# A change to a kernel

A Trainium2 kernel in raw Bass. Each change is traced through the code before it is run; then its result is given, and at the end why.

## The inputs

From the reference program:

~~~python
kernel_name = 'mk_metaformer_d4_conv_nchw384_r4_38385e'
~~~

The reference program's inputs, by name, type and shape:

~~~text
x: float32 [16, 96, 16, 16]
L0_conv_w_large: float32 [96, 1, 13, 13]
L0_conv_w_small: float32 [96, 1, 3, 3]
L0_conv_g_l: float32 [96]
L0_conv_b_l: float32 [96]
L0_conv_m_l: float32 [96]
L0_conv_v_l: float32 [96]
L0_conv_g_s: float32 [96]
L0_conv_b_s: float32 [96]
L0_conv_m_s: float32 [96]
L0_conv_v_s: float32 [96]
L0_conv_g_i: float32 [96]
L0_conv_b_i: float32 [96]
L0_conv_m_i: float32 [96]
L0_conv_v_i: float32 [96]
L0_ffn_gate_w: float32 [96, 4]
L0_ffn_gate_b: float32 [4]
L0_ffn_w1: float32 [4, 96, 384]
L0_ffn_b1: float32 [4, 384]
L0_ffn_w2: float32 [4, 384, 96]
L0_ffn_b2: float32 [4, 96]
L1_conv_Wq: float32 [96, 24]
L1_conv_q_scale: float32 [96]
L1_conv_q_bias: float32 [96]
L1_conv_Wk: float32 [96, 96]
L1_conv_k_scale: float32 [96]
L1_conv_k_bias: float32 [96]
L1_conv_Wv: float32 [192, 96]
L1_conv_v_scale: float32 [192]
L1_conv_v_bias: float32 [192]
L1_conv_Wp: float32 [24, 192]
L1_conv_p_scale: float32 [24]
L1_conv_p_bias: float32 [24]
L1_conv_Wo: float32 [96, 24]
L1_conv_o_scale: float32 [96]
L1_conv_o_bias: float32 [96]
L1_ffn_gate_w: float32 [96, 4]
L1_ffn_gate_b: float32 [4]
L1_ffn_w1: float32 [4, 96, 384]
L1_ffn_b1: float32 [4, 384]
L1_ffn_w2: float32 [4, 384, 96]
L1_ffn_b2: float32 [4, 96]
L2_conv_w_v: float32 [96, 1, 3, 3]
L2_conv_b_v: float32 [96]
L2_conv_w_q: float32 [96, 1, 3, 3]
L2_conv_b_q: float32 [96]
L2_conv_w_k: float32 [96, 1, 3, 3]
L2_conv_b_k: float32 [96]
L2_conv_w_off1: float32 [96, 1, 3, 3]
L2_conv_b_off1: float32 [96]
L2_conv_ln_g: float32 [96]
L2_conv_ln_b: float32 [96]
L2_conv_w_off2: float32 [2, 96]
L2_conv_w_out: float32 [96, 96]
L2_ffn_gate_w: float32 [96, 4]
L2_ffn_gate_b: float32 [4]
L2_ffn_w1: float32 [4, 96, 384]
L2_ffn_b1: float32 [4, 384]
L2_ffn_w2: float32 [4, 384, 96]
L2_ffn_b2: float32 [4, 96]
L3_conv_wq_dw: float32 [96, 1, 3, 3]
L3_conv_wq_bn_g: float32 [96]
L3_conv_wq_bn_b: float32 [96]
L3_conv_wq_bn_m: float32 [96]
L3_conv_wq_bn_v: float32 [96]
L3_conv_wq_pw: float32 [128, 96]
L3_conv_wkv_dw: float32 [96, 1, 3, 3]
L3_conv_wkv_bn_g: float32 [96]
L3_conv_wkv_bn_b: float32 [96]
L3_conv_wkv_bn_m: float32 [96]
L3_conv_wkv_bn_v: float32 [96]
L3_conv_wkv_pw: float32 [256, 96]
L3_conv_wo: float32 [96, 128]
L3_conv_bo: float32 [96]
L3_ffn_W1: float32 [384, 96]
L3_ffn_b1: float32 [384]
L3_ffn_W2: float32 [96, 384]
L3_ffn_b2: float32 [96]
~~~

## The kernel

This version passes the check below. Parts that the changes do not touch are left out, as marked.

~~~python
from contextlib import ExitStack
import numpy as np
import concourse.bass as bass
from concourse import mybir
F32 = mybir.dt.float32
F32R = mybir.dt.float32r
ALU = mybir.AluOpType
ACT = mybir.ActivationFunctionType
AX = mybir.AxisListType
P = 128
C = 96
CB = C + 1
NI = 16
SIDE = 16
PIX = SIDE * SIDE
NT = NI * PIX // P
HALF = C // 2
KL, KS = 13, 3
GC = P // SIDE
NG = C // GC
NE, HID = 4, 4 * C
# ... lines 22 to 24 left out
HEADS, KD, DH = 6, 16, 32
DS = C // 4
SG = HEADS // 2
# ... lines 28 to 31 left out
BN_EPS = 1e-5
def wait(eng, sem, count):
    if isinstance(count, int) and count <= 0:
        return
    eng.wait_ge(sem, count)
class Chain:
    def __init__(self, eng, sem, start=0):
        self.eng, self.sem, self.start, self.n = eng, sem, start, 0
    def sync(self, ins):
        ins.then_inc(self.sem, 1)
        self.n += 1
        self.eng.wait_ge(self.sem, self.start + self.n)
def stay_awake(pe, bank, ident, count):
    for _ in range(count):
        pe.matmul(bank[:, 0:P], ident[:, :], ident[:, :], start=True, stop=True)
def layernorm_stats(dve, chain, tiles, stats, mean, var, eps, rows=P):
    n = len(tiles)
    for j, tile in enumerate(tiles):
        last = dve.bn_stats(stats[0:rows, j, :], tile)
# ... lines 51 to 58 left out
def layernorm_apply(dve, chain, tiles, outs, stats, mean, rstd, rows=P):
# ... lines 60 to 64 left out
        last = dve.tensor_scalar(out, tile, mean[0:rows, j:j + 1], rstd[0:rows, j:j + 1],
                                 ALU.subtract, ALU.mult)
    return last
class Scope:
    def __init__(self, nc, ctx, tag):
        self.nc, self.ctx, self.tag = nc, ctx, tag
    def sb(self, name, shape, dtype=F32):
        return self.ctx.enter_context(self.nc.sbuf_tensor(f"{self.tag}_{name}", shape, dtype))
    def psum(self, name, shape):
        return self.ctx.enter_context(self.nc.psum_tensor(f"{self.tag}_{name}", shape, F32))
    def sem(self, name):
        return self.nc.alloc_semaphore(name=f"{self.tag}_{name}")
QUANT = ("l3_w1", "l3_w2")
# ... lines 78 to 84 stand in the diff
def load_weights(sp, T, A):
    load_expert_weights(sp, T, A, 0)
    for name in QUANT:
        sp.dma_start(T[name][tuple(slice(None) for _ in T[name].shape)], A[name]).then_inc(T["quant_in"], 16)
def load_late(sp, T, A, lo, hi):
# ... lines 90 to 96 stand in the diff
    def __init__(self, s, T, bank):
        self.T, self.bank = T, bank
        self.w1, self.w2 = T["l3_w1"], T["l3_w2"]
        self.w2f = self.w2[:, :, :].rearrange("p k c -> p (k c)")
        self.ones = s.sb("ones", [P, P])
# ... lines 102 to 104 left out
        self.rs_done, self.mu_in, self.centred, self.signs = (
            s.sem(n) for n in ("rs_done", "mu_in", "centred", "signs"))
# ... lines 107 to 109 left out
        T, rs, mu = self.T, self.rs, self.mu
# ... lines 111 to 151 left out
def l0_conv(nc, T, A):
    with ExitStack() as ctx:
# ... lines 154 to 158 left out
        xn = s.sb("xn", [P, 2, C, SIDE])
# ... lines 160 to 163 left out
        bn = s.sb("bn", [P, 4, 3, NG])
        inv = s.sb("inv", [P, 3, NG])
        shift = s.sb("shift", [P, 3, NG])
# ... lines 167 to 169 left out
        mhalf = s.sb("mhalf", [P, 3 * NG])
        stats = s.sb("stats", [P, NT, 6])
        mean = s.sb("mean", [P, NT])
        var = s.sb("var", [P, NT])
        rstd = s.sb("rstd", [P, NT])
        conv = s.sb("conv", [P, 2, PIX])
        back = x0[:, :, :].rearrange("p (h x) c -> p h x c", h=2)
        tp = [s.psum(f"tp{i}", [P, 512]) for i in range(2)]
# ... lines 178 to 187 left out
        dve_step, band_done, full_done, last_done, xn_done = (s.sem(n) for n in
            ("dve_step", "band_done", "full_done", "last_done", "xn_done"))
        shifted = [s.sem(f"shifted{n}") for n in range(2)]
        turned, xt_done, conv_done, conv_out, back_done, back_out = (s.sem(n) for n in
            ("turned", "xt_done", "conv_done", "conv_out", "back_done", "back_out"))
        work = WeightWork(s, T, tp[0])
        F = T["front"].begin(s, T, 0, front_tp, None)
        block = ctx.enter_context(nc.Block())
# ... lines 196 to 202 left out
        def _(sp):
            for h in range(2):
                half = slice(h * SIDE, (h + 1) * SIDE)
                sp.dma_start(x0[:, half, :], A["x_rows"][:, half, :]).then_inc(x0_in[h], 16)
            sp.dma_start(T["ident"][:, :], A["ident"]).then_inc(ident_in, 16)
            sp.wait_ge(w_in, 64)
            load_weights(sp, T, A)
            flat = xt[:, :, :, :].rearrange("p g i r -> p (g i r)")
            each, size, count = 2 * NI * (SIDE + 1), len(LATE), NG - TWICE
            sp.wait_ge(pads, 2)
            for n in range(count):
                g = TWICE + n
                sp.wait_ge(xt_done, g + 1)
                sp.dma_start(flat[UPPER, each * g:each * (g + 1) - 1], flat[LOWER, each * g + 1:each * (g + 1)]
                             ).then_inc(shifted[n % 2], 16)
                load_late(sp, T, A, size * n // count, size * (n + 1) // count)
# ... lines 219 to 255 left out
            def tokens_out(g):
                act.wait_ge(turned, g + 1)
                image = tp[g % 2][:, :].rearrange("p (a i r) -> p (a i) r", a=2, r=SIDE)
                x = xt[:, 2 * g:2 * g + 2, :, :].rearrange("p a i r -> p (a i) r")
                last = act.activation(x[LOWER, :, 1:SIDE + 1], image[LOWER, :, :], ACT.Copy)
                if g < TWICE:
                    last = act.activation(x[UPPER, :, 0:SIDE], image[UPPER, :, :], ACT.Copy)
                last.then_inc(xt_done, 1)
# ... lines 264 to 398 left out
            def turn(g):
                pe.wait_ge(xn_done, next(c for c in range(len(CHUNKS)) if CHUNKS[c] >= GC * (g + 1)))
                if g >= 2:
                    pe.wait_ge(xt_done, g - 1)
                for a in range(2):
                    for h in range(2):
                        x = xn[:, h, GC * g + HC * a:GC * g + HC * (a + 1), :].rearrange("p c x -> p (c x)")
                        for rows in (LOWER, UPPER) if g < TWICE else (LOWER,):
                            last = pe.matmul(tp[g % 2][rows, (2 * a + h) * P:(2 * a + h + 1) * P], x, ident[:, :],
                                             start=True, stop=True)
                last.then_inc(turned, 1)
# ... lines 410 to 457 left out
    half = slice(h * NT // 2, (h + 1) * NT // 2)
    rows = T["scratch"][h * (NI // 2) * PIX:(h + 1) * (NI // 2) * PIX, :]
# ... lines 460 to 478 left out
        last = dve.tensor_tensor(ge[:, d - 1, :, 0:NE - d], prob[:, :, 0:NE - d], prob[:, :, d:NE], ALU.is_ge)
# ... lines 480 to 482 left out
        last = dve.tensor_tensor(rank[:, :, d:NE], rank[:, :, d:NE], ahead, ALU.add)
# ... lines 484 to 498 left out
        self.xn = s.sb("xn", [P, GT, C])
# ... lines 500 to 502 left out
        self.stats = s.sb("stats", [P, GT, 6])
        self.mean, self.var, self.rstd, self.mhalf, self.smax = (s.sb(n, [P, GT]) for n in
                                                                 ("mean", "var", "rstd", "mhalf", "smax"))
# ... lines 506 to 510 left out
        self.T, self.tp, self.gp = T, tp, gp
        self.w1, _, self.gw, _ = T["moe"][layer]
# ... lines 513 to 515 left out
            s.sem(f"front_{n}") for n in ("consts", "var_done", "rstd_done", "xn_done", "turned", "xt_done", "xl_done", "w_high",
                                          "w_low", "gates_in", "gates_read", "logit_done", "exp_done"))
# ... lines 518 to 579 left out
    d, m, v, st = N.diff[:, part], N.mean[:, part], N.var[:, part], N.stats[:, part, :]
# ... lines 581 to 587 left out
class SecondFront:
# ... lines 589 to 594 left out
        self.xn = s.sb("xn", [P, 2, 2, P])
# ... lines 596 to 599 left out
        self.stats = s.sb("stats", [P, NT, 6])
        self.diff, self.mean, self.var, self.rstd, self.mhalf = (s.sb(n, [P, NT]) for n in
                                                                 ("diff", "mean", "var", "rstd", "mhalf"))
    def begin(self, s, T, tp, bank):
        self.T, self.tp, self.bank = T, tp, bank
        (self.consts, self.var_done, self.rstd_done, self.xn_in, self.xn_done, self.turned, self.x_high, self.xl_done,
         self.w_high, self.w2_in, self.scaled, self.step) = (
            s.sem(f"next_{n}") for n in ("consts", "var_done", "rstd_done", "xn_in", "xn_done", "turned", "x_high",
                                         "xl_done", "w_high", "w2_in", "scaled", "step"))
        return self
    def pool_weights(self, pool):
        T, xn = self.T, self.xn
        wpt, sp_ = T["l1_wpt"], T["l1_sp"]
        chain = Chain(pool, self.consts)
# ... lines 614 to 620 left out
        T = self.T
        wqk, wv, wx, wo = T["l1_wqk"], T["l1_wv"], T["l1_wx"], T["l1_wo"]
# ... lines 623 to 630 left out
        xn, xi, xs, xl = self.xn, self.xi, self.xs, self.xl
# ... lines 632 to 656 left out
        wx, wqk, bank = self.T["l1_wx"], self.T["l1_wqk"], self.bank
# ... lines 658 to 670 left out
    def pe_weights(self, pe):
        wpt, wo, bank = self.T["l1_wpt"], self.T["l1_wo"], self.bank
# ... lines 673 to 686 left out
class ThirdFront:
    def __init__(self, nc, ctx):
        s = Scope(nc, ctx, "third")
        self.wst = s.sb("wst", [C, 3, SG * KS, DH])
        self.st = s.sb("st", [C, 2, SG, 2 * PAD, PAD])
        self.xn = s.sb("xn", [P, 2, 4, C])
        self.xp = s.sb("xp", [C, 2, 2 * PAD, PAD])
        self.stats = s.sb("stats", [P, NT, 6])
        self.diff, self.mean, self.var, self.rstd, self.mhalf = (s.sb(n, [P, NT]) for n in
                                                                 ("diff", "mean", "var", "rstd", "mhalf"))
    def begin(self, s, T, tp, bank):
        self.T, self.tp = T, tp
        self.consts, self.var_done, self.rstd_done, self.xn_done, self.turned, self.padded, self.step = (
            s.sem(f"next_{n}") for n in ("consts", "var_done", "rstd_done", "xn_done", "turned", "padded", "step"))
        return self
    def make_taps(self, eng, w):
        shape = [C, SG * KS, DH]
        return eng.tensor_tensor(self.wst[:, w, :, :], self.T["l2_unit"][:, :].unsqueeze(1).broadcast_to(shape),
                                 self.T["l2_stap"][:, w, :].unsqueeze(2).broadcast_to(shape), ALU.mult)
    def stack(self, sp, p, stacked):
        for g in range(SG):
            for r in range(KS):
                sp.dma_start(self.st[DH * r:DH * (r + 1), p % 2, g, 0:PAD + SIDE, :],
                             self.xp[DH * g:DH * (g + 1), p % 2, r:r + PAD + SIDE, :]).then_inc(stacked, 16)
    def sp_tokens(self, sp):
        sp.wait_ge(self.padded, 1)
        self.stack(sp, 0, self.T["stacked"])
# ... lines 714 to 752 left out
    def act_tokens(self, act):
        act.wait_ge(self.consts, 2)
        act.wait_ge(self.turned, 1)
        act.activation(self.xp[:, 0, :, :].rearrange("c (i y) x -> c i y x", i=2)[:, :, 1:SIDE + 1, 1:SIDE + 1],
                       self.tp[0:C, :].rearrange("c (i y x) -> c i y x", i=2, x=SIDE), ACT.Copy
                       ).then_inc(self.padded, 1)
class FourthFront:
    def __init__(self, nc, ctx):
# ... lines 761 to 767 stand in the diff
        self.stats = s.sb("stats", [P, NT, 6])
        self.diff, self.mean, self.var, self.rstd, self.mhalf = (s.sb(n, [P, NT]) for n in
# ... lines 770 to 783 stand in the diff
        chain.sync(pool.tensor_scalar(shift[:, :], bn[:, 3, :], BN_EPS, None, ALU.add))
        chain.sync(pool.tensor_tensor(inv[:, :], shift[:, :], self.mhalf[0:C, 0:2], ALU.pow))
# ... lines 786 to 795 stand in the diff
        for part in (slice(0, GT), slice(GT, NT - GT)):
            pool.tensor_tensor(self.rstd[:, part], self.var[:, part], self.mhalf[:, part], ALU.pow
                               ).then_inc(self.rstd_done, 1)
# ... lines 799 to 802 left out
    def dve_sums(self, dve, chain, g):
        chain.sync(self.dve_group(dve, g))
        token_moments(dve, chain, self, 0, NT - GT, 1e-6).then_inc(self.var_done, 1)
    def dve_tokens(self, dve, chain):
        dve.wait_ge(self.rstd_done, 1)
        for n in range(4):
            ins = dve.tensor_scalar(self.xn[:, n // 2, n % 2, :], self.T["X"][:, n, :], self.mean[:, n:n + 1],
                                    self.rstd[:, n:n + 1], ALU.subtract, ALU.mult)
        ins.then_inc(self.xn_done, 1)
# ... lines 812 to 818 stand in the diff
            ins = pe.transpose(self.tp[0:C, t * P:(t + 1) * P], self.xn[:, 0, t, :], self.T["ident"][:, :])
        ins.then_inc(self.turned, 1)
    def pe_weights(self, pe):
        pe.wait_ge(self.folded, 1)
        pe.matmul(self.bank[0:C, 0:C], self.T["l3_wvt"][:, :], self.T["l3_wo"][:, :], start=True, stop=True)
        pe.matmul(self.bank[:, C:C + 1], self.T["l3_wq"][:, :], self.shift[:, 0:1], start=True, stop=True
                  ).then_inc(self.vw_in, 1)
# ... lines 826 to 828 left out
        pass
    def act_tokens(self, act):
# ... lines 831 to 837 stand in the diff
    w1h, w1l, xn, xt, xh, xl, gate = F.w1h, F.w1l, F.xn, F.xt, F.xh, F.xl, F.gate
    STEPS = NT // GT
    UPS = 4
    with ExitStack() as ctx:
# ... lines 842 to 844 left out
        tp = s.psum("tp", [P, 512])
# ... lines 846 to 857 left out
        block = ctx.enter_context(nc.Block())
# ... lines 859 to 864 left out
        if layer == 0:
            @block.sync
            def _(sp):
                for n in range(1, 3):
                    load_expert_weights(sp, T, A, n)
                for h in range(2):
                    half = slice(h * NT // 2, (h + 1) * NT // 2)
                    rows = T["scratch"][h * (NI // 2) * PIX:(h + 1) * (NI // 2) * PIX, :]
                    sp.wait_ge(added, NE * STEPS // 2 * (h + 1))
# ... lines 874 to 880 stand in the diff
        @block.gpsimd
        def _(pool):
            if layer == 0:
# ... lines 884 to 886 left out
            def rstd_of(g):
                pool.wait_ge(var_done, g)
                pool.tensor_tensor(F.rstd[:, :], F.var[:, :], F.mhalf[:, :], ALU.pow).then_inc(rstd_done, 1)
# ... lines 890 to 904 left out
        def _(dve):
            STATS, APPLY, GATES = 4, 2, 15
            EACH = STATS + APPLY + GATES + 2 * NE
# ... lines 908 to 937 left out
            def step(g, p, last):
# ... lines 939 to 1001 left out
            def turn(g):
                wait(pe, xn_done, g)
                wait(pe, xt_done, g - 1)
                for j in range(GT):
                    last = pe.transpose(tp[0:C, j * P:(j + 1) * P], xn[:, j, :], ident[:, :])
                last.then_inc(turned, 1)
# ... lines 1008 to 1060 left out
def l1_attention(nc, T, A):
    X, ident = T["X"], T["ident"]
    H, NB = HEADS, NI
    VW, VWIDE = DH + 1, 2 * DH
    RX, RQ, RV, RX2 = L1_RX, 3, L1_RV, 2
    NM = 8
    with ExitStack() as ctx:
        s = Scope(nc, ctx, "l1c")
        wv, wx, low = (T[f"l1_{n}"] for n in ("wv", "wx", "low"))
        B = T["second"]
        selr, wh, wl, w2, xn, xi, xs, xl, vs, nmax = (B.selr, B.wh, B.wl, B.w2, B.xn, B.xi, B.xs, B.xl, B.vs, B.nmax)
        stats, diff, mean, var, rstd, mhalf = B.stats, B.diff, B.mean, B.var, B.rstd, B.mhalf
# ... lines 1073 to 1089 left out
        S = {n: s.sem(n) for n in names}
        F = T["front"].begin(s, T, 1, m1, m1[:, 0:GT * NE])
        block = ctx.enter_context(nc.Block())
# ... lines 1093 to 1096 left out
        def _(sp):
            reread_half(sp, T, 1)
        def live(b):
            return 0 <= b < NB
# ... lines 1101 to 1109 left out
                pool.tensor_tensor(rstd[:, part], var[:, part], mhalf[:, part], ALU.pow).then_inc(S["rstd_done"], 1)
# ... lines 1111 to 1113 left out
                pool.tensor_copy(xn[:, b % 2, :, C:CT], xn[:, b % 2, :, C - DS:C]).then_inc(S["xn_done"], 1)
# ... lines 1115 to 1121 left out
            pool.sem_inc(S["xn_done"], BEGUN)
# ... lines 1123 to 1153 left out
                dve.sem_inc(S["var_done"], 1)
            def ln_apply(b):
                wait(dve, S["rstd_done"], (2 * b >= FIRST) + (2 * b >= FIRST + EIGHT))
                wait(dve, S["tok_in"], b - 1)
                for t in range(2):
                    n = 2 * b + t
                    last = dve.tensor_scalar(xn[:, b % 2, t, 0:C], X[:, n, :], mean[:, n:n + 1], rstd[:, n:n + 1],
                                             ALU.subtract, ALU.mult)
                last.then_inc(S["xn_in"], 1)
# ... lines 1163 to 1246 left out
            def tokens_out(b):
                wait(act, S["tok_in"], b + 1)
                wait(act, S["unit_in"], 3 * (b - RX2 + 1))
                wait(act, S["y_in"], b - RX + 1)
                act.activation(xs[:, b % RX2, :], m3[:, 0:PIX], ACT.Copy)
                act.activation(xi[:, b % RX, :], m3[:, 0:PIX], ACT.Copy).then_inc(S["x_high"], 1)
# ... lines 1253 to 1449 left out
PAD = SIDE + 2
L2_LN_EPS = 1e-5
L2_SCALE = HC2 ** -0.5
def l2_conv(nc, T, A):
    X, ident = T["X"], T["ident"]
    TAPS = KS * KS
# ... lines 1456 to 1458 left out
    ROWS = PAD + SIDE
    BATCHES = ((0, NT - GT), (NT - GT, NT))
    B = T["third"]
    wst, st, xn, xp, stats, diff, mean, var, rstd, mhalf = (B.wst, B.st, B.xn, B.xp, B.stats, B.diff, B.mean, B.var,
                                                            B.rstd, B.mhalf)
    stacked, EACH = T["stacked"], 16 * SG * KS
    with ExitStack() as ctx:
        s = Scope(nc, ctx, "l2c")
        taps, bias, lnp, woff, og, coord, mask, mask2, wout = (
            T[f"l2_{n}"] for n in ("taps", "bias", "lnp", "woff", "ref", "coord", "mask", "mask2", "wout"))
# ... lines 1469 to 1487 left out
        tp, qp, ky, fp, vp, vb, mix0, mix1 = (s.psum(n, [P, 512]) for n in
                                              ("tp", "qp", "ky", "fp", "vp", "vb", "mix0", "mix1"))
# ... lines 1490 to 1497 left out
        S = {n: s.sem(n) for n in names}
        F = T["front"].begin(s, T, 2, tp, tp[:, 0:GT * NE])
        block = ctx.enter_context(nc.Block())
        def live(p):
            return 0 <= p < NP
# ... lines 1503 to 1507 left out
        def _(sp):
            for p in range(1, NP):
                wait(sp, S["xp_done"], p + 1)
                wait(sp, S["q_in"], p - 1)
                B.stack(sp, p, stacked)
# ... lines 1513 to 1517 left out
                pool.tensor_tensor(rstd[:, part], var[:, part], mhalf[:, part], ALU.pow).then_inc(S["rstd_done"], 1)
# ... lines 1519 to 1658 left out
            def tokens_out(p):
                wait(act, S["turned"], p + 1)
                wait(act, stacked, EACH * (p - 1))
                wait(act, S["val_done"], p - 1)
                act.activation(images(p)[:, :, 1:SIDE + 1, 1:SIDE + 1],
                               tp[0:C, :].rearrange("c (i y x) -> c i y x", i=2, x=SIDE), ACT.Copy
                               ).then_inc(S["xp_done"], 1)
            def first_tap(p):
                wait(act, S["xp_done"], p + 1)
                wait(act, S["vt_in"], p - 1)
                act.activation(val[:, p % 2, :, :], xp[:, p % 2, 0:ROWS, 0:SIDE],
                               ACT.Identity, scale=taps[:, 3, 0:1], bias=bias[:, 3:4]).then_inc(S["tap_done"], 1)
# ... lines 1671 to 1679 left out
            def queries_out(p):
                wait(act, S["q_in"], p + 1)
                wait(act, S["at_in"], 2 * (p - 1))
                act.activation(q[:, p % 2, :, :].rearrange("c i n -> c (i n)"), qp[0:C, :], ACT.Identity,
                               bias=bias[:, 0:1]).then_inc(S["q_out"], 1)
# ... lines 1685 to 1737 left out
        def _(pe):
            def turn(p):
                wait(pe, S["xn_done"], p + 1)
                wait(pe, S["xp_done"], p)
                for t in range(4):
                    ins = pe.transpose(tp[0:C, t * P:(t + 1) * P], xn[:, p % 2, t, :], ident[:, :])
                ins.then_inc(S["turned"], 1)
            def conv(out, w, p, stride, lo, hi):
                o = out.rearrange("c (i y x) -> c i y x", i=2, x=SIDE // stride)
                for dx in range(lo, hi):
                    for g in range(SG):
                        ins = pe.matmul(o[DH * g:DH * (g + 1)], wst[:, w, KS * g + dx, :],
                                        stacks(p)[:, g, :, 0:SIDE:stride, dx:dx + SIDE:stride],
                                        start=(dx == 0), stop=(dx == KS - 1))
                return ins
# ... lines 1753 to 1804 left out
            def outputs(p, i):
                wait(pe, S["vb_out"], 2 * p + i + 1)
                wait(pe, S["at_out"], 2 * p + i + 1)
                for j in range(4):
                    for g in range(N3):
                        cols = slice(HC2 * g, HC2 * (g + 1))
# ... lines 1811 to 1863 left out
INNER = L3H * L3D
# ... lines 1865 to 1878 left out
    chain.sync(dve.tensor_tensor(v, v, d, ALU.add))
def normalise_tile(eng, N, out, X, n):
# ... lines 1881 to 1899 stand in the diff
        dv = s.sb("dv", [P, 2, 2, INNER])
        dsum = s.sb("dsum", [P, NI, 2, L3H])
        dtot = s.sb("dtot", [P, 1])
        ktv = s.sb("ktv", [INNER, INNER])
# ... lines 1904 to 1910 stand in the diff
        S = {n: s.sem(n) for n in names}
# ... lines 1912 to 1921 stand in the diff
            def add_bias(b):
                wait(pool, S["xn_done"], b + 1)
                x = X[:, 2 * b:2 * b + 2, :]
                pool.tensor_tensor(x, x, bo[:, :].unsqueeze(1).broadcast_to([P, 2, C]), ALU.add
                                   ).then_inc(S["bias_done"], 1)
# ... lines 1927 to 1954 left out
        def _(dve):
# ... lines 1956 to 1970 left out
            def ln_apply(b):
                wait(dve, S["rstd_done"], 1 if 2 * b >= FIRST else 0)
                wait(dve, S["turned"], b - 1)
                for t in range(2):
                    n = 2 * b + t
                    last = dve.tensor_scalar(xn[:, b % 2, t, :], X[:, n, :], mean[:, n:n + 1], rstd[:, n:n + 1],
                                             ALU.subtract, ALU.mult)
                last.then_inc(S["xn_done"], 1)
            def diagonal(b):
                wait(dve, S["qt_in"], b + 1)
                wait(dve, S["kv_out"], b + 1)
                chain.sync(dve.tensor_tensor(prod[:, :, :], qt[:, 0:2 * INNER].rearrange("p (t c) -> p t c", t=2),
                                             kv[:, 2 * b:2 * b + 2, 0:INNER], ALU.mult))
                dve.sem_inc(S["qt_out"], 1)
# ... lines 1985 to 1999 stand in the diff
                wait(dve, S["z_in"], b)
                dve.tensor_tensor(ktv[:, :].rearrange("p (h d) -> p h d", d=L3D),
                                  pp[:, 0:INNER].rearrange("p (h d) -> p h d", d=L3D),
                                  mask[:, :].unsqueeze(2).broadcast_to([INNER, L3H, L3D]), ALU.mult
                                  ).then_inc(S["ktv_out"], 1)
            def output(b):
                wait(dve, S["y_in"], b + 1)
                wait(dve, S["bias_done"], b + 1)
                x = X[:, 2 * b:2 * b + 2, :].rearrange("p t c -> p (t c)")
                dve.tensor_tensor(x, yp[:, 0:2 * C], x, ALU.add).then_inc(S["y_out"], 1)
            N = T["norm"]
            def add_m0(lo, hi):
# ... lines 2012 to 2026 stand in the diff
                    ln_stats(FIRST, NT)
                if live(st):
                    mask_ktv(st)
                if st == NI - 1:
                    dve.wait_ge(S["d_done"], NI)
                    dve.tensor_reduce(dtot[:, :], dsum[:, :, :, :].rearrange("p b t h -> p (b t h)"), AX.X, ALU.add
                                      ).then_inc(S["tot_done"], 1)
                if st == NI:
                    dve.wait_ge(S["m0_in"], 1)
                    chain.sync(dve.tensor_scalar(m0[:, :], tp[:, 0:1], L3_SCALE, None, ALU.mult))
                    dve.wait_ge(S["bias_done"], NI)
# ... lines 2038 to 2054 left out
            dve.wait_ge(S["y_out"], NI)
            add_m0(NT - 2, NT)
        @block.scalar
# ... lines 2058 to 2078 stand in the diff
                    ins = act.activation(kv[:, 2 * b + t, :], bank[:, 0:VW], ACT.Copy)
                ins.then_inc(S["kv_out"], 1)
            def heads_out(b):
                wait(act, S["z_in"], b + 1)
                wait(act, S["y_in"], b)
                act.activation(zt[:, :], zp[:, 0:PIX], ACT.Copy, scale=L3_SCALE).then_inc(S["zt_out"], 1)
# ... lines 2085 to 2099 stand in the diff
                wait(pe, S["xn_done"], b + 1)
                wait(pe, S["xp_done"], b)
# ... lines 2102 to 2116 stand in the diff
                for t in range(2):
                    ins = pe.transpose(qt[:, t * INNER:(t + 1) * INNER], q[:, b % 2, t * P:(t + 1) * P], ident[:, :])
                ins.then_inc(S["qt_in"], 1)
# ... lines 2120 to 2125 stand in the diff
            def keys_by_values(b):
                wait(pe, S["kv_out"], b + 1)
# ... lines 2128 to 2132 left out
            def heads(b):
                wait(pe, S["ktv_out"], b + 1)
                wait(pe, S["dv_done"], b + 1)
                wait(pe, S["consts"], 1)
                wait(pe, S["zt_out"], b)
                pe.matmul(zp[:, 0:PIX], ktv[:, :], q[:, b % 2, :], start=True, stop=False)
                for t in range(2):
                    ins = pe.matmul(zp[:, t * P:(t + 1) * P], dv[:, b % 2, t, :], minus[:, :], start=False,
                                    stop=(t == 1))
                ins.then_inc(S["z_in"], 1)
            def project(b):
                wait(pe, S["zt_out"], b + 1)
                wait(pe, S["y_out"], b)
                for t in range(2):
# ... lines 2147 to 2164 stand in the diff
                if st == NI - 1:
                    pe.wait_ge(S["tot_done"], 1)
                    pe.wait_ge(S["xp_done"], NI)
                    pe.matmul(tp[:, 0:1], ones[:, :], dtot[:, :], start=True, stop=True).then_inc(S["m0_in"], 1)
            stay_awake(pe, qp, ident, 20)
def l3_ffn(nc, T, A, out):
# ... lines 2171 to 2173 left out
    UPS = 3
    QT = QG * TG
    with ExitStack() as ctx:
# ... lines 2177 to 2179 left out
        N = T["norm"]
        kv, m0, xn = T["l3_kv"], T["l3_m0"], N["xn"]
        VW = slice(2 * INNER, 2 * INNER + C)
# ... lines 2183 to 2201 left out
        block = ctx.enter_context(nc.Block())
# ... lines 2203 to 2205 left out
        def _(sp):
            sp.dma_start(out[:, QT:NT, :], X[:, QT:NT, :]).then_inc(S["tail"], 16)
            for g in range(QG):
                sp.wait_ge(S["y_done"], g + 1)
                sp.dma_start(out[:, TG * g:TG * (g + 1), :], y[:, g % 2, :, :]).then_inc(S[f"stored{g % 2}"], 16)
            sp.wait_ge(S["tail"], 16)
            sp.wait_ge(S["stored0"], 16 * ((QG + 1) // 2))
            sp.wait_ge(S["stored1"], 16 * (QG // 2))
        @block.gpsimd
        def _(pool):
            for g in range(2, QG):
                part = slice(TG * g, TG * (g + 1))
                pool.wait_ge(S["var_done"], g - 1)
                pool.tensor_tensor(N["rstd"][:, part], N["var"][:, part], N["mhalf"][:, part], ALU.pow
                                   ).then_inc(S["pow_done"], 1)
                pool.wait_ge(S["pow_done"], g - 1)
                pool.tensor_tensor(N["shift"][:, part], N["shift"][:, part], N["rstd"][:, part], ALU.mult
                                   ).then_inc(S["rstd_done"], 1)
        @block.vector
        def _(dve):
# ... lines 2226 to 2317 left out
        def _(act):
            def normalise(g):
                wait(act, S["rstd_done"], g - 1)
                wait(act, S["turned"], g - 1)
                for j in range(TG):
                    n = TG * g + j
                    ins = act.activation(xn[:, g % 2, j, :], X[:, n, :], ACT.Identity, scale=N["rstd"][:, n:n + 1],
                                         bias=N["shift"][:, n:n + 1])
                ins.then_inc(S["xn_done"], 1)
            def tokens_out(g):
                wait(act, S["turned"], g + 1)
                wait(act, S["up_in"], MS * (g - 1))
                act.activation(xt[0:C, g % 2, 0:512], tp[0][0:C, :], ACT.Copy)
                act.activation(xt[0:C, g % 2, 512:TOKS], tp[1][0:C, 0:TB], ACT.Copy).then_inc(S["xt_done"], 1)
# ... lines 2332 to 2355 left out
        def _(pe):
# ... lines 2357 to 2363 left out
            def turn(g):
                wait(pe, S["xn_done"], g)
                wait(pe, S["xt_done"], g)
                for j in range(TG):
                    ins = pe.transpose(tp[j // 4][0:C, (j % 4) * P:(j % 4 + 1) * P], xn[:, g % 2, j, :], ident[:, :])
                ins.then_inc(S["turned"], 1)
# ... lines 2370 to 2409 left out
def build(nc, A, out):
    with ExitStack() as ctx:
        s = Scope(nc, ctx, "all")
        T = {"X": s.sb("X", [P, NT, C]), "ident": s.sb("ident", [P, P])}
        T["scratch"] = nc.dram_tensor("conv_scratch", [NT * P, C], F32).ap()
        T["moe"] = [(s.sb(f"w1_{n}", [CB, NE * KC, P]), s.sb(f"w2_{n}", [P, NE * KC, C]),
# ... lines 2416 to 2424 stand in the diff
        before = nc.snapshot_sems()
        T["front"] = ExpertFront(nc, ctx)
# ... lines 2427 to 2448 left out
def layouts(v):
# ... lines 2450 to 2465 left out
    def by_pairs(a, first):
        k = a.shape[2]
        out = np.zeros((2, P // 2, 2 * NG, (first + k + 1) // 2, SIDE), f)
        halves = np.transpose(a.reshape(2, P // 2, NG, k, SIDE), (1, 2, 0, 3, 4)).reshape(P // 2, 2 * NG, k, SIDE)
# ... lines 2470 to 2474 left out
    bn = np.stack([np.stack([v[f"L0_conv_{a}_{b}"] for b in "lsi"]) for a in "gbmv"])
    bn = np.transpose(bn.reshape(4, 3, NG, GC), (3, 0, 1, 2))
# ... lines 2477 to 2487 left out
    def stacked(w):
# ... lines 2489 to 2493 left out
    def rows(w, bias):
# ... lines 2495 to 2498 left out
    wq, wk = rows(c["Wq"].T, c["q_bias"]), rows(c["Wk"].T, c["k_bias"])
    wq[C:CT] = wq[C - DS:C]
    A["l1_wqk"] = stacked(np.stack([wq, wk], axis=1))
    scale = np.ones((P, 2, HEADS * KD), f)
# ... lines 2503 to 2524 left out
    stap = np.stack([c[f"w_{k}"].reshape(SG, DH, KS, KS) for k in kinds[0:3]])
    A["l2_stap"] = np.transpose(stap, (3, 2, 0, 1, 4)).reshape(C, 3, SG * KS)
    A["l2_unit"] = np.tile(np.eye(DH, dtype=f), (KS, 1))
# ... lines 2528 to 2537 left out
    A["l2_coord"] = ((SIDE - 1) / 2 - np.stack([px, py, py + SIDE // 2], axis=1)).astype(f)
    A["l2_mask"] = (np.arange(C)[:, None] // (C // NH2) == np.arange(NH2)[None]).astype(f)
# ... lines 2540 to 2546 stand in the diff
    A["l3_wvt"] = c["wkv_pw"][INNER:]
    A["l3_bo"] = np.broadcast_to(c["bo"][None], (P, C))
    A["l3_mask"] = np.repeat(np.eye(L3H, dtype=f), L3D, axis=0)
# ... lines 2550 to 2563 left out
~~~

## The check

Each version is built for the chip and then run in the instruction-level simulator with its race detector on. The run must end, and the outputs must be finite and agree with the reference within bounds. A version can fail by a data race, a semaphore race, a deadlock, NaN or inf, wrong values, a read of memory that it has not written, or a refusal by the build. The simulator fills memory that was never written with NaN and refuses most reads of bytes that still belong to an earlier tile.

## Change 1, to the kernel above

~~~diff
--- before.py
+++ after.py
@@ -78,7 +78,7 @@
 LATE = ("l3_b2", "l1_wqk", "l1_sqk", "l1_wv", "l1_sv", "l1_wpt", "l1_sp", "l1_wo", "l1_wx", "l1_so",
         "l1_low", "l1_sel", "l2_taps", "l2_bias", "l2_lnp", "l2_woff", "l2_ref", "l2_coord", "l2_mask", "l2_mask2",
         "l2_wout", "l2_stap", "l2_unit",
-        "l3_taps", "l3_bn", "l3_wq", "l3_wkv", "l3_wvt", "l3_wo", "l3_bo", "l3_mask")
+        "l3_stap", "l3_sbn", "l3_bn", "l3_wq", "l3_wkv", "l3_wvt", "l3_wo", "l3_bo", "l3_mask")
 def load_expert_weights(sp, T, A, n):
     for t, name in zip(T["moe"][n], ("w1", "w2", "gw", "b2")):
         sp.dma_start(t[tuple(slice(None) for _ in t.shape)], A[f"{name}_{n}"]).then_inc(T["moe_in"][n], 16)
@@ -90,7 +90,7 @@
     for name in LATE[lo:hi]:
         t = T[name]
         if name == "l3_wkv":
-            sp.dma_start(t[:, 0:2 * INNER], A[name]).then_inc(T["late_in"], 16)
+            sp.dma_start(t[0:C, 0:2 * INNER], A[name]).then_inc(T["late_in"], 16)
         else:
             sp.dma_start(t[tuple(slice(None) for _ in t.shape)], A[name]).then_inc(T["late_in"], 16)
 class WeightWork:
@@ -761,7 +761,9 @@
         s = Scope(nc, ctx, "fourth")
         self.inv = s.sb("inv", [C, 2])
         self.shift = s.sb("shift", [C, 2])
-        self.wqt = s.sb("wqt", [C, KS * KS, INNER])
+        self.sinv = s.sb("sinv", [C, 2, SG])
+        self.wst = s.sb("wst", [C, SG, KS, 2, DH])
+        self.st = s.sb("st", [C, 2, SG, SIDE, PAD])
         self.cq = s.sb("cq", [INNER, 1])
         self.xn = s.sb("xn", [P, 2, 2, C])
         self.xp = s.sb("xp", [C, 2, PAD, PAD])
@@ -770,14 +772,21 @@
                                                                  ("diff", "mean", "var", "rstd", "mhalf"))
     def begin(self, s, T, tp, bank):
         self.T, self.tp, self.bank = T, tp, bank
-        (self.consts, self.var_done, self.rstd_done, self.xn_done, self.turned, self.folded, self.vw_in, self.step) = (
-            s.sem(f"next_{n}") for n in ("consts", "var_done", "rstd_done", "xn_done", "turned", "folded", "vw_in",
-                                         "step"))
+        (self.consts, self.var_done, self.rstd_done, self.xn_done, self.turned, self.folded, self.vw_in, self.padded,
+         self.step) = (s.sem(f"next_{n}") for n in ("consts", "var_done", "rstd_done", "xn_done", "turned", "folded",
+                                                    "vw_in", "padded", "step"))
         return self
+    def stack(self, sp, b, stacked):
+        for g in range(SG):
+            for r in range(KS):
+                sp.dma_start(self.st[DH * r:DH * (r + 1), b % 2, g, :, :],
+                             self.xp[DH * g:DH * (g + 1), b % 2, r:r + SIDE, :]).then_inc(stacked, 16)
+    def sp_tokens(self, sp):
+        sp.wait_ge(self.padded, 1)
+        self.stack(sp, 0, self.T["stacked3"][0])
     def pool_weights(self, pool):
-        taps, bn, wq = self.T["l3_taps"], self.T["l3_bn"], self.T["l3_wq"]
-        inv, shift = self.inv, self.shift
-        TAPS = KS * KS
+        taps, sbn, bn = self.T["l3_stap"], self.T["l3_sbn"], self.T["l3_bn"]
+        inv, sinv, shift = self.inv, self.sinv, self.shift
         chain = Chain(pool, self.consts)
         pool.memset(self.mhalf[:, :], -0.5)
         chain.sync(pool.memset(self.xp[:, :, :, :], 0.0))
@@ -786,10 +795,20 @@
         chain.sync(pool.tensor_tensor(inv[:, :], inv[:, :], bn[:, 0, :], ALU.mult))
         chain.sync(pool.tensor_tensor(shift[:, :], bn[:, 2, :], inv[:, :], ALU.mult))
         pool.tensor_tensor(shift[:, :], bn[:, 1, :], shift[:, :], ALU.subtract)
-        chain.sync(pool.tensor_tensor(taps[:, :, :], taps[:, :, :], inv[:, :].unsqueeze(2).broadcast_to([C, 2, TAPS]),
-                                      ALU.mult))
-        chain.sync(pool.tensor_tensor(self.wqt[:, :, :], wq[:, :].unsqueeze(1).broadcast_to([C, TAPS, INNER]),
-                                      taps[:, 0, :].unsqueeze(2).broadcast_to([C, TAPS, INNER]), ALU.mult))
+        chain.sync(pool.tensor_scalar(sbn[:, 1, :, :], sbn[:, 1, :, :], BN_EPS, None, ALU.add))
+        halves = self.mhalf[0:C, 0:2 * SG].rearrange("p (k g) -> p k g", k=2)
+        chain.sync(pool.tensor_tensor(sinv[:, :, :], sbn[:, 1, :, :], halves, ALU.pow))
+        chain.sync(pool.tensor_tensor(sinv[:, :, :], sinv[:, :, :], sbn[:, 0, :, :], ALU.mult))
+        for kind in range(2):
+            t = taps[:, kind, :].rearrange("p (g x) -> p g x", g=SG)
+            last = pool.tensor_tensor(t, t, sinv[:, kind, :].unsqueeze(2).broadcast_to([C, SG, KS]), ALU.mult)
+        chain.sync(last)
+        for kind in range(2):
+            shape = [C, SG * KS, DH]
+            last = pool.tensor_tensor(self.wst[:, :, :, kind, :].rearrange("p g x m -> p (g x) m"),
+                                      self.T["l2_unit"][:, :].unsqueeze(1).broadcast_to(shape),
+                                      taps[:, kind, :].unsqueeze(2).broadcast_to(shape), ALU.mult)
+        chain.sync(last)
         pool.sem_inc(self.folded, 1)
     def pool_rstd(self, pool):
         pool.wait_ge(self.var_done, 1)
@@ -812,7 +831,7 @@
     def dve_weights(self, dve, chain):
         dve.wait_ge(self.vw_in, 1)
         dve.tensor_copy(self.cq[:, :], self.bank[:, C:C + 1])
-        dve.tensor_copy(self.T["l3_wkv"][:, 2 * INNER:2 * INNER + C], self.bank[0:C, 0:C])
+        dve.tensor_copy(self.T["l3_wkv"][0:C, 2 * INNER:2 * INNER + C], self.bank[0:C, 0:C])
     def pe_turn(self, pe):
         pe.wait_ge(self.xn_done, 1)
         for t in range(2):
@@ -831,7 +850,7 @@
         act.wait_ge(self.folded, 1)
         act.wait_ge(self.turned, 1)
         act.activation(self.xp[:, 0, 1:SIDE + 1, 1:SIDE + 1],
-                       self.tp[0:C, 0:PIX].rearrange("c (y x) -> c y x", x=SIDE), ACT.Copy)
+                       self.tp[0:C, 0:PIX].rearrange("c (y x) -> c y x", x=SIDE), ACT.Copy).then_inc(self.padded, 1)
 def moe(nc, T, A, layer, follow=None):
     w1, w2, gw, b2 = T["moe"][layer]
     X, ident, F = T["X"], T["ident"], T["front"]
@@ -874,7 +893,7 @@
                     sp.dma_start(rows.rearrange("(p x) c -> p x c", x=SIDE), X[:, half, :]).then_inc(T["stored"][h], 16)
                     if h == 0:
                         reread_half(sp, T, h)
-        if layer == 1:
+        if layer > 0:
             @block.sync
             def _(sp):
                 follow.sp_tokens(sp)
@@ -1881,19 +1900,20 @@
     return eng.tensor_scalar(out, X[:, n, :], N["mean"][:, n:n + 1], N["rstd"][:, n:n + 1], ALU.subtract, ALU.mult)
 def l3_conv(nc, T, A):
     X, ident = T["X"], T["ident"]
-    TAPS = KS * KS
     VW = INNER + INNER + C
     FIRST = NT - GT
     with ExitStack() as ctx:
         s = Scope(nc, ctx, "l3c")
-        taps, bn, wq, wkv, wvt, wo, bo, mask = (T[f"l3_{n}"] for n in
-                                                ("taps", "bn", "wq", "wkv", "wvt", "wo", "bo", "mask"))
+        wq, wkv, wo, bo, mask = (T[f"l3_{n}"] for n in ("wq", "wkv", "wo", "bo", "mask"))
         B = T["fourth"]
-        shift, wqt, cq, xn, xp, stats, diff, mean, var, rstd, mhalf = (
-            B.shift, B.wqt, B.cq, B.xn, B.xp, B.stats, B.diff, B.mean, B.var, B.rstd, B.mhalf)
+        shift, wst, sx, cq, xn, xp, stats, diff, mean, var, rstd, mhalf = (
+            B.shift, B.wst, B.st, B.cq, B.xn, B.xp, B.stats, B.diff, B.mean, B.var, B.rstd, B.mhalf)
+        stacked, EACH = T["stacked3"], 16 * SG * KS
+        HALF, HP = 2 * DH, PIX // 2
         ones = s.sb("ones", [P, P])
         minus = s.sb("minus", [P, P])
-        ykv = s.sb("ykv", [C, 2, PIX])
+        ykv = s.sb("ykv", [CB, 2, PIX])
+        yq = s.sb("yq", [C, 2, PIX])
         q = s.sb("q", [INNER, 2, PIX])
         kv, m0 = T["l3_kv"], T["l3_m0"]
         prod = s.sb("prod", [P, 2, INNER])
@@ -1904,7 +1924,8 @@
         zt = s.sb("zt", [INNER, PIX])
         tp, qp, qt, kv0, kv1, pp, zp, yp = (s.psum(n, [P, 512]) for n in
                                             ("tp", "qp", "qt", "kv0", "kv1", "pp", "zp", "yp"))
-        names = ("consts", "bias_done", "tap_done",
+        pw = qt[:, 2 * INNER:2 * INNER + PIX]
+        names = ("consts", "bias_done", "conv_in", "yq_done", "row_in", "row_done",
                  "var_done", "rstd_done", "dve_step", "xn_done", "turned", "xp_done", "ykv_done", "q_in", "q_out",
                  "qt_in", "qt_out", "d_done", "dv_done", "kv_in", "kv_out", "ktv_in", "ktv_out", "z_in", "zt_out",
                  "y_in", "y_out", "tot_done", "m0_in", "first_var", "first_rstd")
@@ -1912,10 +1933,24 @@
         block = ctx.enter_context(nc.Block())
         def live(b):
             return 0 <= b < NI
+        def places(kind):
+            for half in range(2):
+                rows = slice(HALF * half + DH * kind, HALF * half + DH * (kind + 1))
+                yield rows, slice(0, PIX), slice(DH * half, DH * (half + 1)), slice(0, PIX)
+                yield rows, slice(PIX, PIX + HP), slice(2 * DH, C), slice(HP * half, HP * (half + 1))
+        @block.sync
+        def _(sp):
+            for b in range(1, NI):
+                wait(sp, S["xp_done"], b + 1)
+                wait(sp, S["conv_in"], b - 1)
+                B.stack(sp, b, stacked[b % 2])
         @block.gpsimd
         def _(pool):
             N = T["norm"]
-            pool.memset(ones[:, :], 1.0)
+            pool.memset(ones[:, :], 1.0).then_inc(S["row_done"], 1)
+            pool.wait_ge(S["row_done"], 1)
+            pool.memset(ykv[C:CB, :, :], 1.0).then_inc(S["row_done"], 1)
+            pool.wait_ge(S["row_done"], 2)
             def rstd_of(n, part):
                 pool.wait_ge(S["var_done"], n)
                 pool.tensor_tensor(rstd[:, part], var[:, part], mhalf[:, part], ALU.pow).then_inc(S["rstd_done"], 1)
@@ -1985,15 +2020,11 @@
                 dve.tensor_reduce(dsum[:, b, :, :].rearrange("p t h -> p (t h)"),
                                   prod[:, :, :].rearrange("p t (h d) -> p (t h) d", d=L3D), AX.X, ALU.add
                                   ).then_inc(S["d_done"], 1)
-            def conv_kv(b):
-                wait(dve, S["tap_done"], b + 1)
-                y3 = ykv[:, b % 2, :].rearrange("c (y x) -> c y x", x=SIDE)
-                for t in range(1, TAPS):
-                    image = xp[:, b % 2, t // KS:t // KS + SIDE, t % KS:t % KS + SIDE]
-                    ins = dve.scalar_tensor_tensor(out=y3, in0=image, scalar=taps[:, 1, t:t + 1], in1=y3,
-                                                   op0=ALU.mult, op1=ALU.add)
-                    if t < TAPS - 1:
-                        chain.sync(ins)
+            def kv_taps_out(b):
+                wait(dve, S["conv_in"], b + 1)
+                wait(dve, S["kv_in"], b - 1)
+                for rows, cols, chans, pixels in places(1):
+                    ins = dve.tensor_copy(ykv[chans, b % 2, pixels], qp[rows, cols])
                 ins.then_inc(S["ykv_done"], 1)
             def mask_ktv(b):
                 wait(dve, S["ktv_in"], b + 1)
@@ -2012,15 +2043,18 @@
                 chain.sync(dve.scalar_tensor_tensor(out=X[:, lo:hi, :], in0=kv[:, lo:hi, 2 * INNER:VW],
                                                     scalar=m0[:, 0:1], in1=X[:, lo:hi, :], op0=ALU.mult, op1=ALU.add))
             dve.sem_inc(S["xn_done"], 2)
+            dve.wait_ge(S["row_in"], 1)
+            dve.wait_ge(S["row_done"], 2)
+            dve.tensor_copy(wkv[C:CB, :], pp[0:1, 0:VW]).then_inc(S["row_done"], 1)
             for st in range(-2, NI + 2):
                 if live(st - 2):
                     output(st - 2)
-                if live(st + 3) and st + 3 > 1:
-                    ln_apply(st + 3)
+                if live(st + 4):
+                    ln_apply(st + 4)
                 if live(st):
                     diagonal(st)
                 if live(st + 1):
-                    conv_kv(st + 1)
+                    kv_taps_out(st + 1)
                 if st == -1:
                     dve.tensor_scalar(minus[:, :], ident[:, :], -1.0, None, ALU.mult).then_inc(S["consts"], 1)
                 if st == 3:
@@ -2058,21 +2092,21 @@
         def _(act):
             def tokens_out(b):
                 wait(act, S["turned"], b + 1)
-                wait(act, S["q_in"], b - 1)
-                wait(act, S["ykv_done"], b - 1)
+                wait(act, stacked[b % 2], EACH * (b // 2))
                 act.activation(xp[:, b % 2, 1:SIDE + 1, 1:SIDE + 1],
                                tp[0:C, 0:PIX].rearrange("c (y x) -> c y x", x=SIDE), ACT.Copy
                                ).then_inc(S["xp_done"], 1)
-            def first_tap(b):
-                wait(act, S["xp_done"], b + 1)
-                wait(act, S["kv_in"], b - 1)
-                act.activation(ykv[:, b % 2, :].rearrange("c (y x) -> c y x", x=SIDE), xp[:, b % 2, 0:SIDE, 0:SIDE],
-                               ACT.Identity, scale=taps[:, 1, 0:1], bias=shift[:, 1:2]).then_inc(S["tap_done"], 1)
+            def q_taps_out(b):
+                wait(act, S["conv_in"], b + 1)
+                wait(act, S["q_in"], b - 1)
+                for rows, cols, chans, pixels in places(0):
+                    ins = act.activation(yq[chans, b % 2, pixels], qp[rows, cols], ACT.Copy)
+                ins.then_inc(S["yq_done"], 1)
             def queries_out(b):
                 wait(act, S["q_in"], b + 1)
                 wait(act, S["z_in"], b - 1)
                 wait(act, S["qt_in"], b - 1)
-                act.activation(q[:, b % 2, :], qp[:, 0:PIX], ACT.Identity, bias=cq[:, 0:1]).then_inc(S["q_out"], 1)
+                act.activation(q[:, b % 2, :], pw, ACT.Identity, bias=cq[:, 0:1]).then_inc(S["q_out"], 1)
             def kv_out(b):
                 wait(act, S["kv_in"], b + 1)
                 for t, bank in enumerate((kv0, kv1)):
@@ -2085,15 +2119,14 @@
             act.sem_inc(S["xp_done"], 1)
             for st in range(-2, NI + 1):
                 if live(st):
+                    queries_out(st)
                     kv_out(st)
-                if live(st + 2) and st + 2 > 0:
-                    tokens_out(st + 2)
+                if live(st + 1):
+                    q_taps_out(st + 1)
+                if live(st + 3) and st + 3 > 0:
+                    tokens_out(st + 3)
                 if live(st - 1):
                     heads_out(st - 1)
-                if live(st + 2):
-                    first_tap(st + 2)
-                if live(st + 1):
-                    queries_out(st + 1)
         @block.tensor
         def _(pe):
             def turn(b):
@@ -2102,15 +2135,24 @@
                 for t in range(2):
                     ins = pe.transpose(tp[0:C, t * P:(t + 1) * P], xn[:, b % 2, t, :], ident[:, :])
                 ins.then_inc(S["turned"], 1)
-            def conv_q(b):
-                wait(pe, S["xp_done"], b + 1)
+            def conv(b):
+                wait(pe, stacked[b % 2], EACH * (b // 2 + 1))
+                wait(pe, S["yq_done"], b)
+                wait(pe, S["ykv_done"], b)
+                for third in range(2):
+                    for dx in range(KS):
+                        for half in range(2):
+                            g = 2 if third else half
+                            cols, lines = ((slice(PIX, PIX + HP), slice(SIDE // 2 * half, SIDE // 2 * (half + 1)))
+                                           if third else (slice(0, PIX), slice(0, SIDE)))
+                            o = qp[HALF * half:HALF * (half + 1), cols].rearrange("c (y x) -> c y x", x=SIDE)
+                            ins = pe.matmul(o, wst[:, g, dx, :, :].rearrange("p k m -> p (k m)"),
+                                            sx[:, b % 2, g, lines, dx:dx + SIDE], start=(dx == 0), stop=(dx == KS - 1))
+                ins.then_inc(S["conv_in"], 1)
+            def queries(b):
+                wait(pe, S["yq_done"], b + 1)
                 wait(pe, S["q_out"], b)
-                o = qp[:, 0:PIX].rearrange("c (y x) -> c y x", x=SIDE)
-                for t in range(TAPS):
-                    dy, dx = t // KS, t % KS
-                    ins = pe.matmul(o, wqt[:, t, :], xp[:, b % 2, dy:dy + SIDE, dx:dx + SIDE],
-                                    start=(t == 0), stop=(t == TAPS - 1))
-                ins.then_inc(S["q_in"], 1)
+                pe.matmul(pw, wq[:, :], yq[:, b % 2, :], start=True, stop=True).then_inc(S["q_in"], 1)
             def turn_queries(b):
                 wait(pe, S["q_out"], b + 1)
                 wait(pe, S["qt_out"], b)
@@ -2120,6 +2162,7 @@
             def keys_values(b):
                 wait(pe, S["ykv_done"], b + 1)
                 wait(pe, S["kv_out"], b)
+                wait(pe, S["row_done"], 3)
                 for t, bank in enumerate((kv0, kv1)):
                     ins = pe.matmul(bank[:, 0:VW], ykv[:, b % 2, t * P:(t + 1) * P], wkv[:, :], start=True, stop=True)
                 ins.then_inc(S["kv_in"], 1)
@@ -2147,18 +2190,19 @@
                     ins = pe.matmul(yp[:, t * C:(t + 1) * C], zt[:, t * P:(t + 1) * P], wo[:, :], start=True, stop=True)
                 ins.then_inc(S["y_in"], 1)
             pe.sem_inc(S["turned"], 1)
+            pe.matmul(pp[0:1, 0:VW], shift[:, 1:2], wkv[0:C, :], start=True, stop=True).then_inc(S["row_in"], 1)
             for st in range(-2, NI + 1):
                 if live(st):
+                    queries(st)
                     keys_values(st)
-                if live(st + 2) and st + 2 > 0:
-                    turn(st + 2)
+                if live(st + 1):
+                    conv(st + 1)
+                if live(st + 3) and st + 3 > 0:
+                    turn(st + 3)
+                if live(st - 1):
+                    heads(st - 1)
                 if live(st):
                     turn_queries(st)
-                if live(st - 1):
-                    heads(st - 1)
-                if live(st + 1):
-                    conv_q(st + 1)
-                if live(st):
                     keys_by_values(st)
                 if live(st - 1):
                     project(st - 1)
@@ -2416,9 +2460,10 @@
                      s.sb(f"gw_{n}", [CB, NE]), s.sb(f"b2_{n}", [P, NE, C])) for n in range(3)]
         for name in QUANT + LATE:
             shape = list(A[name].shape)
-            T[name] = s.sb(name, [C, 2 * INNER + C] if name == "l3_wkv" else shape)
+            T[name] = s.sb(name, [CB, 2 * INNER + C] if name == "l3_wkv" else shape)
         T["quant_in"], T["late_in"] = s.sem("quant_in"), s.sem("late_in")
         T["stacked"] = s.sem("stacked")
+        T["stacked3"] = [s.sem(f"stacked3{n}") for n in range(2)]
         T["stored"] = [s.sem(f"stored{h}") for h in range(2)]
         T["reread"] = [s.sem(f"reread{h}") for h in range(2)]
         T["moe_in"] = [s.sem(f"moe_in{n}") for n in range(3)]
@@ -2540,7 +2585,10 @@
     A["l2_mask2"] = (np.arange(HG * KP)[:, None] // KP == np.arange(C)[None] % HC2 // (HC2 // HG)).astype(f)
     A["l2_wout"] = c["w_out"].T
     c = {k[8:]: a for k, a in v.items() if k.startswith("L3_conv_")}
-    A["l3_taps"] = np.stack([c["wq_dw"].reshape(C, KS * KS), c["wkv_dw"].reshape(C, KS * KS)], axis=1)
+    stap = np.stack([c[f"{w}_dw"].reshape(SG, DH, KS, KS) for w in ("wq", "wkv")])
+    A["l3_stap"] = np.transpose(stap, (3, 2, 0, 1, 4)).reshape(C, 2, SG * KS)
+    sbn = np.stack([np.stack([c[f"{w}_bn_{a}"].reshape(SG, DH) for w in ("wq", "wkv")]) for a in "gv"])
+    A["l3_sbn"] = np.tile(np.transpose(sbn, (3, 0, 1, 2)), (KS, 1, 1, 1))
     A["l3_bn"] = np.transpose(np.stack([np.stack([c[f"{w}_bn_{a}"] for w in ("wq", "wkv")]) for a in "gbmv"]),
                               (2, 0, 1))
     A["l3_wq"], A["l3_wkv"], A["l3_wo"] = c["wq_pw"].T, c["wkv_pw"].T, c["wo"].T
~~~

### Trace

1. The diff in order.
- `LATE`: `l3_taps` becomes `l3_stap` and `l3_sbn`, one entry more. `l3_wkv` loads into rows 0:C of a 97-row tile.
- `FourthFront`: `wqt` goes; `sinv`, `wst`, `st`, semaphore `padded`, `stack` and `sp_tokens` come; `pool_weights` folds the new taps; `act_tokens` increments `padded`.
- `moe`: the SP block now runs for every layer above 0.
- `l3_conv`: `ykv` gets row 96, `yq` is new, and `pw` is a view in bank `qt`. New semaphores are `conv_in`, `yq_done`, `row_in`, `row_done`. SP gets a stacking loop. DVE's `conv_kv` becomes `kv_taps_out`; ACT's `first_tap` becomes `q_taps_out`; PE gets `conv`, `queries` and a row matmul. Stage orders shift.
- `build` and `layouts`: `stacked3`, the wkv shape, and the new arrays.

2. Layouts. `stap` is (kind, g, d, dy, dx), transposed to (dy, d, kind, g, dx), so partition 32·dy+d holds tap row dy. `stack` puts `xp[32g:32g+32, r:r+16]` on partitions 32r, which agrees. `sbn` becomes (d, a, kind, g) tiled three times, matching `sinv[:, kind, :]`. `wst[p,g,dx,kind,m]` is unit times tap, so output row 32·kind+m is channel 32g+m. The values are right.

3. Pool folding. Does each dependent step wait? The `sbn` add, power and product are each `chain.sync`ed. Two tap products end in a synced one, as do two `wst` products. `mhalf[0:C, 0:6]` fits, NT being 32. The late-load waits that protect `l3_sbn` are among the left-out lines.

4. `conv` in bank `qp`. `HALF` is locally 64 and HP is 128. For third=0, half 0 writes rows 0:64 and half 1 rows 64:128, columns 0:256. For third=1 the columns are 256:384, eight lines each. Does the second group's start flag damage the first? The Trainium skill's PSUM page says it clears bits and not data, over the quadrants written; the first groups have finished, so they stand.

5. Evacuation of `qp`. `places(0)` reads rows 0:32 and 64:96 on ACT; `places(1)` reads 32:64 and 96:128 on DVE. These are different quadrants of one bank, which that page allows at once. Third-group targets are channels 64:96, pixels 128·half, matching `conv`. `conv(b)` waits `yq_done`≥b and `ykv_done`≥b before overwriting, so no engine is still reading.

6. Stacking counts. EACH is 16·9=144. b=0 is stacked in `moe` after `padded`. `tokens_out(2)` waits `stacked3[0]`≥144; `tokens_out(3)` waits `stacked3[1]`≥144; `tokens_out(15)` waits 7·144=1008, covering stacks 1 to 13. `conv(15)` waits 1152. SP's `stack(b)` waits `conv_in`≥b-1, so `conv(b-2)` has read the slot. Could one semaphore mix two stacks? `stack(b+2)` needs `conv(b)`, which waited for the whole of `stack(b)`. The counts separate.

7. The bias row. Pool takes `row_done` to 1 and 2, and DVE takes it to 3 after waiting for 2 and `row_in`. `keys_values` waits for 3. `pp` is reused by `keys_by_values(0)` only after that, so DVE's read of `pp[0:1]` is over. `ykv` row 96 is set before use, and `wkv` row 96 is written across all VW columns.

8. Deadlock. At st=-2, PE `turn(1)` needs `xn_done` 2 and `xp_done` 1, both preset. At st=-1, `conv(0)` needs 144, then `turn(2)` needs `xn_done` 3 from DVE's `ln_apply(2)` at st=-2. At st=0, `queries(0)` and `keys_values(0)` use the taps of conv 0, and `turn(3)` needs `ln_apply(3)` from st=-1. A middle trip, st=7: `conv(8)` needs `ykv_done` 8 from DVE at st=6. Last, `conv(15)` at st=14. No cycle shows.

9. Bank `qt`. Since `q` has INNER partitions and was filled from `qp[:, 0:PIX]`, INNER is 128, so `qt[:, 0:256]` holds the turned queries and `pw` is 256:512 of the same 2 KiB bank. The old `conv_q` wrote `qp`, apart from DVE's reads. Same-bank users now are `queries(b)` (PE write), `queries_out(b)` (ACT read), `turn_queries(b)` (PE write) and `diagonal(b)` (DVE read). `turn_queries(b)` waits `q_out`≥b+1 and `qt_out`≥b, which closes it against ACT and the earlier DVE read.

10. Is `queries(b+1)` ordered after `diagonal(b)`? It waits `wait(pe, S["yq_done"], b + 1)` and `wait(pe, S["q_out"], b)` only. For b+1=5: `yq_done`≥6 comes from ACT's `q_taps_out(5)`, which needs `conv_in` 6; `conv(5)` needs `ykv_done` 5, which DVE gives at its st=3. `q_out`≥5 comes from `queries_out(4)`. `diagonal(4)` sits in DVE's st=4 and can begin only when `turn_queries(4)` raises `qt_in`, late in PE's st=4. What PE then meets is `keys_by_values(4)` on `kv_out` 5 and `project(3)` on `zt_out` 4 and `y_out` 3; none is raised by `diagonal(4)`. A wait of `keys_by_values` may be left out, but the printed ones do not include `qt_out`.

11. Hence PE may write `qt[:, 256:512]` while DVE reads `qt[:, 0:256]` in the multiply of `diagonal(4)`, and ACT's `queries_out(5)` may read the bank too. All four quadrants are shared. Disjoint columns do not help: the skill's PSUM page says a TensorE write and a VectorE read in one bank and quadrant collide, and to guard by bank rather than address. The only `qt_out` wait printed is in `turn_queries`, later in the trip.

12. Other operands: matmuls write 64, 1 or 128 rows from starts 0 or 64; copies start at multiples of 32; Pool touches only SBUF. `st` adds 6912 bytes, `wst` 2304 and `yq` 2048, while `wqt` frees 4608; the total cannot be formed.

13. Weighing: layout, stacking counts and row protocol hold. The missing order between `diagonal(b)` and `queries(b+1)` in bank `qt` recurs every trip and is the fault met first, a bank conflict. The remaining doubt is whether the left-out lines order it or whether the check reports disjoint columns.

Verdict before the run: it fails with a data race (chance of passing: 36 in 100).

### Result

The version failed with a data race.

~~~text
PsumBankConflict: PSUM bank conflict (core 0): PE WRITE(l3c_qt) and the earlier DVE READ(l3c_qt) both use PSUM bank 2, partitions 0-31, and nothing orders them: the earlier instruction is DVE instruction #2492 and engine PE is only synchronized with DVE instructions through #2488.
Prior Instruction I-11518 : DVE TensorTensor wait:S[l3c_kv_out]>=1 out=[dt.float32@l3c_prod_set:[[256, 128], [1, 256]]] in=[dt.float32@l3c_qt_set:[[512, 128], [1, 256]], dt.float32@l3_kv_set:[[11264, 128], [352, 2], [1, 128]]] op=AluOpType.mult  update:S[l3c_dve_step]++1
Current Instruction I-12258 :  PE Matmult wait:S[l3c_q_out]>=1 out=[dt.float32@l3c_qt_set+256:[[512, 128], [1, 256]]] in=[dt.float32@l3c_yq_set+256:[[512, 96], [1, 256]], dt.float32@all_l3_wq_set:[[128, 96], [1, 128]]] start_tensor_calc=True stop_tensor_calc=True tile_size=(128, 128) tile_position=(0, 0)  update:S[l3c_q_in]++1
~~~

## Trying a fix

Steps 10 and 11 found it. In the message, PE's matmul waiting `q_out`>=1 is `queries(1)`, writing `l3c_qt_set+256`; DVE #2492, waiting `kv_out`>=1, is the multiply of `diagonal(0)`. PE knows DVE only through #2488, so `queries(b)` needs `qt_out`>=b.

~~~diff
--- before.py
+++ after.py
@@ -2152,4 +2152,5 @@
             def queries(b):
                 wait(pe, S["yq_done"], b + 1)
+                wait(pe, S["qt_out"], b)
                 wait(pe, S["q_out"], b)
                 pe.matmul(pw, wq[:, :], yq[:, b % 2, :], start=True, stop=True).then_inc(S["q_in"], 1)
~~~

`diagonal(b - 1)` raises `qt_out` to b only after its multiply is complete, so PE's write, and through `q_in` ACT's read in `queries_out(b)`, follow it. No cycle shows: that multiply needs `turn_queries(b - 1)` and `kv_out(b - 1)`, both a stage earlier, and precedes `kv_taps_out(b)`. No count or space changes. The remaining risk is a later fault or a wrong value which the first stop hid; a pass is likely. Chance of passing: 80 in 100.

The patched version passed the check.

The run confirms that the `qt_out` wait orders bank `qt`, that the trips end without a deadlock, and that no second fault was hidden; the patched version was not run on a chip. This cures the fault. It gives up the overlap of `queries(b)` with the multiply of `diagonal(b - 1)`. The PE work behind it had none to give up: `keys_values(b)` already waits for `ykv_done`≥b+1, which DVE raises in `kv_taps_out(b)`, after that multiply. The same wait in `turn_queries(b)` now adds nothing, since PE has already passed it.

## Why change 1 failed

The rule that decides is in the message and in the Trainium skill's PSUM page: two engines may not use one bank and quadrant at once, disjoint columns included. Before the change the projected queries went to `qp`, and in the printed lines only `turn_queries` wrote `qt`, behind its own `qt_out` wait. A chip would be harmed if the two overlap in time: a collision error and wrong read data.

The trace in hindsight. The forecast before the first run was right, and steps 10 and 11 decided it. The run shows the fault already at b=0, where step 10 traced b=4.

Step 3 left the load waits to unprinted lines, and step 12 formed no total; the failing version reached the simulator, so the build accepted the space. Step 13's doubt whether disjoint columns are reported is settled: they are.

Step 11 also named ACT's read in `queries_out(5)`. Its own waits on `q_in`, `z_in` and `qt_in` did not order it after DVE's read in `diagonal(4)`. In the patched version `q_in` does, because `queries(5)` raises it only after waiting for `qt_out`.

To carry over. When a change moves a matmul output into free columns of a PSUM bank already in use, check that each new access, the matmul's write and the read of its result alike, is ordered against every other engine's reads and writes in the same bank and 32-partition quadrant, whatever their columns. The order may come from a wait of its own or through a chain of other waits.
